# A change to a kernel

A Trainium2 kernel in raw Bass. Each change is traced through the code before it is run; then its result is given, and at the end why.

## The inputs

From the reference program:

~~~python
kernel_name = 'mk_seq_postln_d4_jaxref_r8_6b11e8'
~~~

The reference program's inputs, by name, type and shape:

~~~text
L0_attn_x: float32 [4, 512, 128]
L0_attn_time_decay: float32 [128, 1]
L0_attn_time_first: float32 [128, 1]
L0_attn_time_mix: float32 [1, 1, 128]
L0_attn_Wk: float32 [128, 128]
L0_attn_Wv: float32 [128, 128]
L0_attn_Wr: float32 [128, 128]
L0_attn_Wo: float32 [128, 128]
L0_ffn_W: float32 [8, 128, 128]
L0_ffn_b: float32 [8, 128]
L0_ffn_logits: float32 [8]
L0_ffn_u: float32 [8]
L1_attn_Wq: float32 [8, 8]
L1_attn_Wk: float32 [8, 8]
L1_attn_Wv: float32 [8, 8]
L1_attn_W_out: float32 [128, 128]
L1_attn_b_out: float32 [128]
L1_ffn_gate_w: float32 [8, 128]
L1_ffn_gate_b: float32 [8]
L1_ffn_w1: float32 [8, 128, 176]
L1_ffn_b1: float32 [8, 176]
L1_ffn_w3: float32 [8, 128, 176]
L1_ffn_b3: float32 [8, 176]
L1_ffn_w2: float32 [8, 176, 128]
L1_ffn_b2: float32 [8, 128]
L1_ffn_sw1: float32 [128, 176]
L1_ffn_sb1: float32 [176]
L1_ffn_sw3: float32 [128, 176]
L1_ffn_sb3: float32 [176]
L1_ffn_sw2: float32 [176, 128]
L1_ffn_sb2: float32 [128]
L2_attn_wq: float32 [128, 128]
L2_attn_wk: float32 [128, 128]
L2_attn_wv: float32 [128, 128]
L2_attn_wo: float32 [128, 128]
L2_ffn_ln1_w: float32 [128]
L2_ffn_ln2_w: float32 [128]
L2_ffn_wqkv: float32 [192, 128]
L2_ffn_wo: float32 [128, 128]
L2_ffn_gate_w: float32 [8, 128]
L2_ffn_w13: float32 [8, 512, 128]
L2_ffn_w2: float32 [8, 128, 256]
L3_attn_Wq: float32 [128, 128]
L3_attn_bq: float32 [128]
L3_attn_Wk: float32 [128, 32]
L3_attn_bk: float32 [32]
L3_attn_Wv: float32 [128, 32]
L3_attn_bv: float32 [32]
L3_attn_Wo: float32 [128, 128]
L3_attn_bo: float32 [128]
L3_attn_slopes: float32 [16]
L3_ffn_ln1_g: float32 [128]
L3_ffn_ln1_b: float32 [128]
L3_ffn_w1: float32 [512, 128]
L3_ffn_b1: float32 [512]
L3_ffn_ln2_g: float32 [512]
L3_ffn_ln2_b: float32 [512]
L3_ffn_w2: float32 [128, 512]
L3_ffn_b2: float32 [128]
~~~

## The kernel

This version passes the check below. Parts that the changes do not touch are left out, as marked.

~~~python
from contextlib import ExitStack
import numpy as np
import concourse.bass as bass
from concourse import mybir
F32 = mybir.dt.float32
BF16 = mybir.dt.bfloat16
ALU = mybir.AluOpType
ACT = mybir.ActivationFunctionType
AX_X = mybir.AxisListType.X
AX_XY = mybir.AxisListType.XY
P = 128
NB = 4
T = 512
NT = T // P
H = 16
HD = P // H
GH = 4
NG = H // GH
PARTS = 3
STACK = HD * PARTS * PARTS
# ... lines 21 to 33 left out
NORM_BASE = [sum(NB * len(NORMS[q]) for q in range(p)) for p in range(9)]
LAYERS = [
    dict(phase=L1_ATTN, kv=H, scale=P ** -0.5, causal=False, rope=None, alibi=False),
    dict(phase=L2_ATTN, kv=H, scale=HD ** -0.5, causal=True, rope=0, alibi=False),
    dict(phase=L2_GQA, kv=NG, scale=HD ** -0.5, causal=True, rope=1, alibi=False),
    dict(phase=L3_ATTN, kv=NG, scale=1.0, causal=True, rope=None, alibi=True),
]
PREP_USES = [5 if c["rope"] is not None else 3 for c in LAYERS]
PREP_BASE = [sum(NB * n for n in PREP_USES[:i]) for i in range(4)]
CHAINS = [(0,), (1, 2), (3,)]
_WHOLE = [(t, [j]) for t in range(NT) for j in range(GH)]
_CAUSAL = [(t, [j]) for t in range(2) for j in range(GH)] + [(2, [0, 1]), (2, [2, 3]), (3, [0, 1, 2, 3])]
ST_ITEMS = [_CAUSAL if c["causal"] else _WHOLE for c in LAYERS]
S_ITEMS = [[(NT - 1 - t, js) for t, js in _CAUSAL] if c["causal"] else _WHOLE for c in LAYERS]
NI = [len(x) for x in S_ITEMS]
ITEM_BASE = [sum(NB * NG * n for n in NI[:i]) for i in range(4)]
# ... lines 50 to 55 left out
def kt_end(L, kt):
    return max(i for i, (t, _) in enumerate(ST_ITEMS[L]) if t == kt) + 1
def neighbours(L, b, g):
    chain = next(c for c in CHAINS if L in c)
    at = chain.index(L)
    before = chain[at - 1] if at else None
    after = chain[at + 1] if at + 1 < len(chain) else None
    is_first, is_last = isinstance(b, int) and b == 0, isinstance(b, int) and b == NB - 1
    last_block = None if is_first and before is None else (before, NB - 1) if is_first else (L, b - 1)
    next_block = None if is_last and after is None else (after, 0) if is_last else (L, b + 1)
    prev = (L, b, g - 1) if g else last_block and (*last_block, NG - 1)
    follow = (L, b, g + 1) if g < NG - 1 else next_block and (*next_block, 0)
    ahead = (L, b, g + 2) if g < 2 else next_block and (*next_block, g - 2)
    return prev, follow, ahead, next_block if g == 0 else None, last_block
NORM_BESIDE, LINEAR_SUM_BESIDE, LINEAR_NORM_BESIDE = 1, 6, 8
XT_BESIDE, LINEAR_BESIDE, LINEAR_XT_BESIDE = 3, 4, 11
SHIFT_BESIDE = 7
AFTER = {L1_MOE: 1, L2_MOE: 3}
PE_START = {L1_MOE: {0: 0, 1: 1, 2: 2, 3: 3, 4: 4}, L2_MOE: {0: 0, 1: 1, 2: 2}}
DVE_START = {L1_MOE: {0: 0, 1: 1, 2: 2, 3: 3}, L2_MOE: {3: 2}}
ACT_START = {L1_MOE: {5: ["v"], 6: ["q0"], 7: ["q1"], 8: ["k0"], 9: ["k1"]}, L2_MOE: {1: ["q"], 2: ["k"], 6: ["q1"], 8: ["k1"]}}
PE_PREP = {True: {0: 0, 2: 1, 4: 2, 6: 3, 8: 4}, False: {0: 0, 2: 1, 4: 2}}
DVE_PREP = {True: {0: 0, 2: 1, 4: 2, 6: 3}, False: {5: 2}}
# ... lines 79 to 84 stand in the diff
EARLIER = dict(norm=(2, 1), stats2=(2, 1), norm2=(2, 3), xt=(2, 6), out=(2, 7))
GATED_FIRST = NB - 1
LOGITS_AT, GATES_AT = {2: 0, 4: 1, 9: 2}, 9
GATES_T_AT = {5: 0, 7: 1, 9: 2}
TERNARY_ABS_AT, TERNARY_SUM_AT, TERNARY_AT, SLOPES_AT = (2, 0), (2, 1), (2, 8), (3, 12)
LATE_LOGITS_AT, LATE_GATES_AT, LATE_T_AT = 8, 9, 11
GATED_BY = {0: L1_MOE, 2: L2_MOE}
BEFORE = {L1_MOE: 0, L2_MOE: 2}
MOE_CHUNKS = {L1_MOE: 13, L2_MOE: 16}
MOE_BASE = {L1_MOE: 0, L2_MOE: NB * 13}
W_COLS, _at = {}, 0
for _n, _w in [("l0_k", P), ("l0_v", P), ("l0_r", P), ("l0_o", P), ("l1_out", P),
               ("l2_q", P), ("l2_qs", P), ("l2_k", P), ("l2_ks", P), ("l2_v", P), ("l2_o", P),
               ("g_q", P), ("g_qs", P), ("g_k", 32), ("g_ks", 32), ("g_v", 32), ("g_o", P),
               ("l3_q", P), ("l3_k", 32), ("l3_v", 32), ("l3_o", P), ("l1_gate", E), ("l2_gate", E)]:
    W_COLS[_n] = (_at, _at + _w)
    _at += _w
# ... lines 102 to 136 left out
def at_least(eng, sem, count):
    if isinstance(count, int) and count <= 0:
        return
    eng.wait_ge(sem, count)
def build(nc, d):
    ctx = ExitStack()
    with ctx:
        def sb(name, shape, dt=F32):
            return ctx.enter_context(nc.sbuf_tensor(name, shape, dt))
        def sem(name):
            return ctx.enter_context(nc.semaphore(name))
# ... lines 148 to 158 left out
        identb = sb("identb", [P, P], BF16)
        maskb = sb("maskb", [P, P], BF16)
# ... lines 161 to 174 left out
        QS = sb("QS", [P, H, T], BF16)
        KS = sb("KS", [P, H, T], BF16)
        PQ = sb("PQ", [P, PARTS, T], BF16)
        PK = sb("PK", [P, PARTS, T], BF16)
        QF = sb("QF", [P, T])
        KF = sb("KF", [P, T])
# ... lines 181 to 186 left out
        PT = [sb(f"PT{i}", [P, GH, T]) for i in range(2)]
        M = [sb(f"M{i}", [P, NT * GH]) for i in range(2)]
        MR = sb("MR", [P, NT * GH])
        MS = [sb(f"MS{i}", [P, NT, PARTS, GH], BF16) for i in range(2)]
        MSB = [sb(f"MSB{i}", [PARTS * GH, T], BF16) for i in range(2)]
        OT = sb("OT", [P, T])
        OR = sb("OR", [P, NT * GH])
# ... lines 194 to 217 left out
        GWP = sb("GWP", [P, NB * NT, PARTS, NGATE], BF16)
        rev = sb("rev", [P, E])
        sel0 = sb("sel0", [P, 12, E])
        A1 = [PT[0][:, 0, :], PT[0][:, 1, :]]
        U1 = [PT[0][:, 2, :], PT[0][:, 3, :]]
        S1 = [sb(f"S1{i}", [P, T])[:, :] for i in range(2)]
        H1 = [PT[1][:, i, :] for i in range(NT)] + [sb("H4", [P, T])[:, :]]
        XM0, XM, KM, KE = (PT[0][:, i, :] for i in range(4))
        SG, KV, RWKV = (PT[1][:, i, :] for i in range(3))
        cols0 = sb("cols0", [P, 4])
        HG = PT[0]
        HT2 = PT[1]
# ... lines 230 to 235 left out
        LD_1 = 16 * (4 + 3 * H + 4)
        ld_c, ld_w0 = sem("load_first"), sem("load_l0_weights")
        ld_x, ld_0, ld_w, ld_1, ld_m1, ld_m2, ld_f = (sem("load_" + n) for n in
                                                      ("x", "l0", "weights", "l1", "moe1", "moe2", "ffn"))
        pool_const = sem("pool_const")
        pool_passed, pe_passed = sem("pool_passed"), sem("pe_passed")
        y_ready, y_added, var_ready, rstd_ready, normed, x_saved, xt_ready, xt_evac, out_done = (sem(n) for n in (
            "pe_y", "dve_y_added", "dve_var", "pool_rstd", "dve_normed", "pool_x_saved", "pe_xt", "act_xt", "dma_out"))
        z_sem, z2_sem, sel_ready, xm0_ready, xm_ready, kvr_ready, km_ready, ke_ready, rwkv_ready, y0_done = (sem(n) for n in (
            "act_z", "dve_z", "dve_sel", "pool_xm0", "dve_xm", "pe_kvr", "dve_km", "act_ke", "dve_rwkv", "pe_l0_done"))
        c0a, c0b, sg_ready = sem("act_cols0"), sem("dve_cols0"), sem("act_sigmoid")
        kv_ready = sem("dve_kv")
        (proj_ready, prep_evac, parts_ready, parts_stored, v_placed, s_ready, max_done, m_split, mt_ready, m_evac,
         st_ready, exp_done, pv_done, o_evac, ot_ready, o_normed, ao_ready, ao_evac, xts_ready, alibi_rows) = (sem(n) for n in (
             "pe_proj", "prep_evac", "pool_parts", "dma_parts", "pool_v", "pe_scores", "dve_max", "dve_shift",
             "pe_shift", "act_shift", "pe_scores_t", "act_exp", "pe_pv", "act_o", "pe_o_t", "dve_o", "pe_ao", "act_ao",
             "pool_xts", "dma_alibi"))
# ... lines 253 to 258 stand in the diff
         h_ready, yc_done) = (sem(n) for n in (
             "pe_logits", "dve_gmax", "act_gexp", "dve_gates", "pe_gates_t", "act_gates_t", "pool_rwb", "pe_ab", "act_a", "dve_u",
             "act_silu", "dve_h", "pe_chunk"))
        (qs_ready, qm_ready, fu_ready, fb_ready, fg_ready, fv_ready, fr_ready, fn_ready, ft_ready, ft_evac) = (sem(n) for n in (
            "dve_absum", "pe_absum", "pe_up", "dve_up", "act_gelu", "dve_fvar", "pool_frstd", "dve_fnorm", "pe_ft", "act_ft"))
        scr_q = nc.dram_tensor("scr_q", [H * STACK * T], BF16, kind="Internal").ap().tensor
        scr_k = nc.dram_tensor("scr_k", [H * STACK * T], BF16, kind="Internal").ap().tensor
        def wc(name):
            return WC[:, W_COLS[name][0]:W_COLS[name][1]]
        def cc(name, i=0, rows=P):
            return CC[0:rows, C_COLS[name][0] + i:C_COLS[name][0] + i + 1]
        def rc(name):
            return RC[:, R_COLS[name][0]:R_COLS[name][1]]
        def blk(t, b):
            return t[:, b * T:(b + 1) * T] if isinstance(b, int) else t[:, bass.ds(b * T, T)]
        def tiles(ap, n=NT):
            return ap.rearrange("p (a b) -> p a b", a=n)
        Y = bank[6]
# ... lines 277 to 284 left out
        def prep_uses(L):
            return ["q", "qs", "k", "ks", "v"] if LAYERS[L]["rope"] is not None else ["q", "k", "v"]
        def U(L, b, g):
            return (b + NB * L) * NG + g
        def half(L, b, g):
            return (b + NB * L) * 2 + g // 2
        def item(L, b, g, i=0):
            return (b * NG + g) * NI[L] + (ITEM_BASE[L] + i)
        def sequence(L, unit, Fori):
            for g in range(NG):
                unit(L, 0, g)
            with Fori(1, NB - 1) as b:
                for g in range(NG):
                    unit(L, b, g)
            for g in range(NG):
                unit(L, NB - 1, g)
        def xt_bank(p, b):
            here = p in (L1_ATTN, L2_ATTN, L2_GQA, L3_ATTN) and not (is_last(b) and p != L2_ATTN)
            return bank[6] if here else bank[7]
        def prep_bank(L, b, what):
            if isinstance(b, int) and b == 0 and starts_chain(L):
                return bank[3 + "qkv".index(what)] if L == 0 else bank[7]
            return bank[6]
        def gate_part(p, part):
            return (0 if p == L1_MOE else 2) + part
        def gate_tiles(part):
            return slice(GATED_FIRST * NT, NB * NT) if part else slice(0, GATED_FIRST * NT)
        def starts_chain(L):
            return any(L == c[0] for c in CHAINS)
        def ends_chain(L):
            return any(L == c[-1] for c in CHAINS)
        def q_from(L, t):
# ... lines 317 to 322 stand in the diff
        def _(sp):
            xT = d["xT"].rearrange("c (b t) -> c b t", b=NB)
            sp.dma_start(CC[:, :], d["cols"]).then_inc(ld_c, 16)
            sp.dma_start(XTP[:, 0, 1:T + 1], xT[:, 0, :]).then_inc(ld_c, 16)
            sp.dma_start(WC[:, 0:4 * P], d["wpack"][:, 0:4 * P]).then_inc(ld_w0, 16)
            sp.dma_start(RC[:, :], d["rows"].partition_broadcast(P)).then_inc(ld_0, 16)
            sp.dma_start(XTP[:, 1:NB, 1:T + 1], xT[:, 1:NB, :]).then_inc(ld_x, 16)
            sp.dma_start(W0[:, :, :], d["L0_ffn_W"].rearrange("n d e -> d n e")).then_inc(ld_0, 16)
            sp.dma_start(ident[:, :], d["ident"]).then_inc(ld_x, 16)
            sp.dma_start(tiles(X[:, :], NB * NT), d["L0_attn_x"].rearrange("b (t p) c -> p (b t) c", p=P)).then_inc(ld_x, 16)
            sp.dma_start(WC[:, 4 * P:W_TOTAL], d["wpack"][:, 4 * P:W_TOTAL]).then_inc(ld_w, 16)
            sp.dma_start(QS[STACK:P, :, :], d["qpad"]).then_inc(ld_1, 16)
            sp.dma_start(KS[STACK:P, :, :], d["kpad"]).then_inc(ld_1, 16)
            sp.dma_start(identb[:, :], d["identb"]).then_inc(ld_1, 16)
            sp.dma_start(maskb[:, :], d["maskb"]).then_inc(ld_1, 16)
            sp.wait_ge(pool_const, 1)
            for i, n in enumerate(("l1_wq", "l1_wk", "l1_wv")):
                for h in range(H):
                    sp.dma_start(WQKV1[h * HD:(h + 1) * HD, i, h * HD:(h + 1) * HD], d[n]).then_inc(ld_1, 16)
# ... lines 342 to 352 left out
            def store_parts(L, b):
                B = b + NB * L
                nk = LAYERS[L]["kv"] * HD
                for g in range(NG):
                    at_least(sp, stack_landed[g], B * 32)
                at_least(sp, parts_ready, B * 2 + 1)
                for j in range(PARTS):
                    sp.dma_start(bass.AP(tensor=scr_q, offset=j * T, ap=[[9 * T, P], [3 * T, 3], [1, T]]),
                                 PQ[:, :, :]).then_inc(parts_stored, 16)
                at_least(sp, parts_ready, B * 2 + 2)
                for i in range(PARTS):
                    sp.dma_start(bass.AP(tensor=scr_k, offset=3 * i * T, ap=[[9 * T, nk], [T, 3], [1, T]]),
                                 PK[0:nk, :, :]).then_inc(parts_stored, 16)
                at_least(sp, parts_stored, (B + 1) * 96)
            def load_stack(L, b, g):
                if not (L == 0 and isinstance(b, int) and b == 0):
                    if isinstance(b, int) and b == 0:
                        sp.wait_ge(st_ready, item(L - 1, NB - 1, g, NI[L - 1]))
                    else:
                        sp.wait_ge(st_ready, item(L, b - 1, g, NI[L]))
                sp.dma_start(QS[0:STACK, g * GH:(g + 1) * GH, :],
                             bass.AP(tensor=scr_q, offset=g * GH * STACK * T, ap=[[T, STACK], [STACK * T, GH], [1, T]])
                             ).then_inc(stack_landed[g], 16)
                n = GH if LAYERS[L]["kv"] == H else 1
                sp.dma_start(KS[0:STACK, g * n:(g + 1) * n, :],
                             bass.AP(tensor=scr_k, offset=g * n * STACK * T, ap=[[T, STACK], [STACK * T, n], [1, T]])
                             ).then_inc(stack_landed[g], 16)
            def load_shift(L, b, g):
                at_least(sp, m_evac, U(L, b, g) + 1)
                for i in range(PARTS):
                    sp.dma_start(QS[ROWS_SHIFT + i:ROWS_SHIFT + i + 1, g * GH:(g + 1) * GH, :],
                                 MSB[g % 2][i * GH:(i + 1) * GH, :]).then_inc(shift_landed[g % 2], 16)
            def attention_sp(L):
                if LAYERS[L]["alibi"]:
                    sp.wait_ge(slope_ready, 1)
                    sp.wait_ge(st_ready, ITEM_BASE[L])
                    for i in range(PARTS):
                        for k in range(2):
                            r = STACK + 2 * i + k
                            sp.dma_start(QS[r:r + 1, :, :], slope_w[:, i, :]).then_inc(alibi_rows, 16)
                    sp.dma_start(KS[STACK:STACK + ALIBI, 0:NG, :], d["kpos"]).then_inc(alibi_rows, 16)
# ... lines 394 to 398 left out
                def unit(L, b, g):
                    prev, follow, ahead, prep, end = neighbours(L, b, g)
# ... lines 401 to 404 left out
                    if prep:
                        store_parts(*prep)
                        load_stack(*prep, 0)
                    elif g >= 2 and ahead:
                        load_stack(ahead[0], ahead[1], g - 1)
# ... lines 410 to 424 left out
        def _(pool):
            g = nc.gpsimd
            def wait(sem, count):
                at_least(pool, sem, count)
                if not isinstance(count, int):
                    pool.sem_inc(pool_passed, 1)
# ... lines 431 to 434 left out
            g.iota(rev[:, :], pattern=[[-1, E]], base=E, channel_multiplier=0, allow_small_or_imprecise_dtypes=True)
# ... lines 436 to 448 left out
            g.memset(VA[:, :, :, HD:HD + 1], 1.0)
            g.memset(RWT[:, :], 0.0).then_inc(pool_const, 1)
            pool.drain()
            def rstd(idx, eps):
                wait(var_ready, idx + 1)
# ... lines 454 to 456 left out
            def post_root(p, b):
                n0 = norm_index(p, b)
                if p == L2_GQA:
                    wait(var_ready, n0 + 1)
                    g.tensor_copy(blk(X1, b), YB[:, :, :].rearrange("p a b -> p (a b)")).then_inc(x_saved, 1)
                rstd(n0, LN_EPS)
            def post_save(p, b):
                pi = post_index(p, b)
                n0 = norm_index(p, b)
                if p in (L2_GQA, LAST):
                    return
                wait(normed, pi + 1) if len(NORMS[p]) == 1 else wait(var_ready, n0 + 2)
                if p in NEXT_BIAS:
                    if p == L0_MIX:
                        wait(sel_ready, 1)
                    bias = NEXT_BIAS[p]()
                    g.tensor_tensor(tiles(blk(X, b)), N1[:, :, :], bias.rearrange("p (a b) -> p a b", a=1).to_broadcast([P, NT, P]),
                                    ALU.add).then_inc(x_saved, 1)
                else:
                    g.tensor_copy(blk(X, b), N1[:, :, :].rearrange("p a b -> p (a b)")).then_inc(x_saved, 1)
                if len(NORMS[p]) == 2:
                    rstd(n0 + 1, LN_EPS)
            def post(p, b):
                post_root(p, b)
                post_save(p, b)
            def layer0_pool(b):
                if not is_last(b):
                    if is_first(b):
                        pool.wait_ge(ld_x, 48)
                    shifted(b + 1)
                if not is_first(b):
                    post(L0_MIX, b - 1)
# ... lines 489 to 513 stand in the diff
                wait(prep_evac, (b + 1) * PREP_USES[L] + PREP_BASE[L])
                wait(pv_done, (U(L, b, gg) - 3) * NT)
                g.tensor_copy(VA[:, :, gg * n:(gg + 1) * n, 0:HD],
                              VST[:, :, gg * n * HD:(gg + 1) * n * HD].rearrange("p t (h e) -> p t h e", e=HD)
                              ).then_inc(v_placed, 1)
            def shift(L, b, gg):
                m = M[gg % 2][:, :].rearrange("p (t j) -> p t j", j=GH)
                r = MR[:, :].rearrange("p (t j) -> p t j", j=GH)
                to = MS[gg % 2]
                wait(max_done, item(L, b, gg, NI[L]))
                wait(mt_ready, U(L, b, gg) - 1)
                g.tensor_copy(to[:, :, 0, :], m)
                pool.drain()
                g.tensor_tensor(r, m, to[:, :, 0, :], ALU.subtract)
                pool.drain()
                g.tensor_copy(to[:, :, 1, :], r)
                pool.drain()
                g.tensor_tensor(to[:, :, 2, :], r, to[:, :, 1, :], ALU.subtract).then_inc(m_split, 1)
            def start_pool(L):
                if L:
                    prep_pool(L, 0)
                for gg in range(3):
                    place_v(L, 0, gg)
            def attention_pool(L):
                p = LAYERS[L]["phase"]
                if starts_chain(L):
                    shift(L, 0, 0)
# ... lines 541 to 559 stand in the diff
            def moe_pool(p):
                def body(b):
                    if p == L1_MOE:
                        wait(gt_evac, b * 2 + 2)
                        wait(y_ready, b + NB * p)
                        g.tensor_copy(RWB[:, :], blk(RW9, b)).then_inc(rwb_ready, 1)
                    if not is_first(b):
                        post(p, b - 1)
                post(LAYERS[BEFORE[p]]["phase"], NB - 1)
                for_blocks(pool, body)
                start_pool(AFTER[p])
                post(p, NB - 1)
            for_inner_blocks(pool, layer0_pool)
            post(L0_MIX, NB - 1)
            post(L0_LINEAR, NB - 1)
            start_pool(0)
            attention_pool(0)
            moe_pool(L1_MOE)
# ... lines 578 to 581 left out
            def ffn_pool(b):
                wait(fv_ready, b + 1)
# ... lines 584 to 590 left out
        def _(act):
            a = nc.scalar
            def xt_out(p, b):
# ... lines 594 to 598 left out
                elif p == L2_GQA:
                    i = a.activation(dst, src, ACT.Copy, scale=cc("ln2_w"))
                elif p == L3_ATTN:
# ... lines 602 to 617 left out
            def layer0_act(b):
# ... lines 619 to 622 left out
                if not is_first(b):
                    xt_out(L0_MIX, b - 1)
                    if is_last(b):
                        for what in ("q", "k", "v", "q1", "k1"):
                            prep_act(0, 0, what)
                    xt_out(L0_LINEAR, b - 1)
            def prep_act(L, b, what):
                c = LAYERS[L]
                B = b + NB * L
                base = b * PREP_USES[L] + PREP_BASE[L]
                nk = c["kv"] * HD
                rope = c["rope"] is not None
                i = 0 if what[0] == "q" else 1
                f, parts, n = ((QF, PQ, P), (KF, PK, nk))[i]
                if what == "xts" and isinstance(b, int):
                    return
                if what == "xts":
                    act.wait_ge(xt_evac, post_index(c["phase"] - 1, b) + 1)
                    at_least(act, proj_ready, base)
                    a.activation(XTS[:, :], blk(XT, b), ACT.Copy).then_inc(xts_ready, 1)
                elif what == "v":
                    if c["alibi"]:
                        return
                    act.wait_ge(proj_ready, base + PREP_USES[L])
                    at_least(act, v_placed, B * NG)
                    a.activation(VST[:, :, 0:nk], tiles(prep_bank(L, b, "v")[:, :])[:, :, 0:nk], ACT.Copy).then_inc(prep_evac, 1)
                elif what in ("q", "k"):
                    act.wait_ge(proj_ready, base + i + 1)
                    at_least(act, parts_ready, B * 2 - 1 + i)
                    at_least(act, parts_stored, B * 96)
                    if c["alibi"]:
                        k = dict(func=ACT.Identity, scale=HD ** -0.5 if i == 0 else 1.0, bias=bqs[:, :] if i == 0 else cc("bk", rows=n))
                    else:
                        k = dict(func=ACT.Copy)
                    a.activation(parts[0:n, 0, :], prep_bank(L, b, what)[0:n, :], **k).then_inc(cast_done, 1)
                    a.activation(f[0:n, :], prep_bank(L, b, what)[0:n, :], **k).then_inc(prep_evac, 1)
                elif what[1] == "0":
                    act.wait_ge(rotated, b * 2 + (NB * 2 * (L - 1) + i + 1))
                    at_least(act, parts_stored, B * 96)
                    a.activation(parts[0:n, 0, :], f[0:n, :], ACT.Copy).then_inc(cast_done, 1)
                else:
                    act.wait_ge(rest_ready, B * 2 + i + 1)
                    a.activation(parts[0:n, 1, :], RA[0:n, i, :], ACT.Copy).then_inc(cast_done, 1)
            def m_out(L, b, g):
# ... lines 667 to 669 left out
                a.activation(MSB[g % 2][:, :], bank[7][0:PARTS * GH, 0:T // 2].bitcast(BF16), ACT.Copy).then_inc(m_evac, 1)
# ... lines 671 to 673 left out
            def ao_out(L, b):
                B = b + NB * L
                act.wait_ge(ao_ready, B + 1)
                at_least(act, y_ready, b + NB * LAYERS[L]["phase"])
                a.activation(AOT[:, :], bank[6][:, :], ACT.Copy).then_inc(ao_evac, 1)
            def attention_act(L):
                c = LAYERS[L]
                p = c["phase"]
# ... lines 682 to 684 left out
                def unit(L, b, g):
                    u = U(L, b, g)
                    prev, follow, ahead, prep, end = neighbours(L, b, g)
                    for i, (kt, js) in enumerate(ST_ITEMS[L]):
                        q0 = q_from(L, kt)
                        w = T - q0
                        act.wait_ge(st_ready, item(L, b, g, i) + 1)
                        at_least(act, pv_done, u * NT + kt - 1)
                        a.activation(PT[kt % 2][:, js[0]:js[-1] + 1, q0:T],
                                     tiles(bank[st_bank(L, g, i)][:, 0:w * len(js)], len(js)), ACT.Exp,
                                     scale=c["scale"]).then_inc(exp_done, 1)
                        if prep:
                            for what in places[LAYERS[prep[0]]["rope"] is not None].get(i, ()):
                                prep_act(*prep, what)
# ... lines 699 to 704 left out
                        if end and (g, i) == end_at(L, b)["out"]:
                            xt_out(LAYERS[end[0]]["phase"], end[1])
# ... lines 707 to 709 left out
                if ends_chain(L):
                    o_out(L, U(L, NB - 1, NG - 1), NG - 1)
# ... lines 712 to 715 left out
            def moe_act(p):
                L = BEFORE[p]
                n = MOE_CHUNKS[p]
                def body(b):
                    k0 = b * n + MOE_BASE[p]
                    for c in range(n):
# ... lines 722 to 730 left out
                        if is_first(b):
                            if c == 0:
                                ao_out(L, NB - 1)
                            if c == XT_OUT_AT:
                                xt_out(LAYERS[L]["phase"], NB - 1)
                            if c == LATE_GATES_AT:
                                gate_exp(p, 1)
                        elif c == XT_OUT_AT:
                            xt_out(p, b - 1)
                        if is_last(b):
                            for what in ACT_START[p].get(c, ()):
                                prep_act(AFTER[p], 0, what)
# ... lines 743 to 778 left out
        def _(dve):
# ... lines 780 to 846 left out
            def pick():
# ... lines 848 to 855 left out
                v.scalar_tensor_tensor(sel0[:, 7, :], sel0[:, 6, :], sel0[:, 4, 3:4], rev[:, :], ALU.is_ge, ALU.mult)
# ... lines 857 to 872 left out
            def layer0_dve(b):
# ... lines 874 to 884 left out
                for i, src in enumerate((KV, KE)):
# ... lines 886 to 913 left out
            def prep_dve(L, b, i):
                c = LAYERS[L]
                B = b + NB * L
                base = b * PREP_USES[L] + PREP_BASE[L]
                what = prep_uses(L)[i]
                nk = c["kv"] * HD
                if what == "v":
                    if c["alibi"]:
                        dve.wait_ge(proj_ready, base + i + 1)
                        at_least(dve, v_placed, B * NG)
                        v.tensor_tensor(VST[:, :, 0:nk], tiles(prep_bank(L, b, "v")[:, :])[:, :, 0:nk],
                                        rc("bv").rearrange("p (a b) -> p a b", a=1).to_broadcast([P, NT, nk]), ALU.add).then_inc(prep_evac, 1)
                elif c["rope"] is not None:
                    n, k = (P, 0) if what[0] == "q" else (nk, 1)
                    sw = len(what) == 2
                    dve.wait_ge(proj_ready, base + i + 1)
                    at_least(dve, parts_ready, B * 2 - 1 + k)
                    v.tensor_tensor((RB if sw else RA)[0:n, k, :], prep_bank(L, b, what)[0:n, :], tables[0:n, c["rope"], int(sw), :],
                                    ALU.mult).then_inc(prep_evac, 1)
            def reduce(L, b, g, i):
                t, js = S_ITEMS[L][i]
                kl = k_to(L, t)
                dve.wait_ge(s_ready, item(L, b, g, i) + 1)
                if i == 0:
                    at_least(dve, m_split, U(L, b, g) - 1)
                v.tensor_reduce(M[g % 2][:, t * GH + js[0]:t * GH + js[-1] + 1], tiles(bank[S_ORDER[L][i]][:, 0:kl * len(js)], len(js)),
                                AX_X, ALU.max, negate=True).then_inc(max_done, 1)
            def o_norm(L, b, g, u):
                dve.wait_ge(ot_ready, u + 1)
                o = bank[7][:, :].rearrange("p (t j e) -> p t j e", t=NT, j=GH)
                r = OR[:, :].rearrange("p (t j e) -> p t j e", t=NT, j=GH)
                v.reciprocal(r, o[:, :, :, HD:HD + 1])
                dve.drain()
                v.tensor_tensor(AO[:, :, g * 32:(g + 1) * 32].rearrange("p t (j e) -> p t j e", j=GH), o[:, :, :, 0:HD],
                                r.to_broadcast([P, NT, GH, HD]), ALU.mult).then_inc(o_normed, 1)
            def attention_dve(L):
                c = LAYERS[L]
                p = c["phase"]
# ... lines 952 to 964 left out
                def unit(L, b, g):
                    u = U(L, b, g)
                    prev, follow, ahead, prep, end = neighbours(L, b, g)
                    for i in range(NI[L]):
                        if ahead and i < NI[ahead[0]]:
                            reduce(*ahead, i)
                        if prep:
                            at = DVE_PREP[LAYERS[prep[0]]["rope"] is not None]
                            if i in at:
                                prep_dve(*prep, at[i])
                        if prev and i == O_NORM_AT:
                            o_norm(*prev, u - 1)
                        if end and (g, i) == Y_SUM_AT:
                            post_sum(LAYERS[end[0]]["phase"], end[1])
                        if end and (g, i) == Y_STATS_AT:
                            post_stats(LAYERS[end[0]]["phase"], end[1])
                        if end and (g, i) == end_at(L, b)["norm"]:
                            post_norm(LAYERS[end[0]]["phase"], end[1])
                        if end and (g, i) == end_at(L, b)["stats2"]:
                            post_stats2(LAYERS[end[0]]["phase"], end[1])
                        if end and (g, i) == end_at(L, b)["norm2"]:
                            post_norm2(LAYERS[end[0]]["phase"], end[1])
# ... lines 987 to 999 left out
                if ends_chain(L):
                    o_norm(L, NB - 1, NG - 1, U(L, NB - 1, NG - 1))
            def top(src, onehot, tmp, mx):
# ... lines 1003 to 1006 left out
                v.tensor_tensor(tmp, src, bc(mx), ALU.is_ge)
# ... lines 1008 to 1014 left out
            def gates(p, part):
# ... lines 1016 to 1019 left out
                parts = GWP[:, t, :, :]
# ... lines 1021 to 1054 left out
                v.tensor_copy(parts[:, :, 0, :], gw)
                dve.drain()
                v.tensor_tensor(gwr, gw, parts[:, :, 0, :], ALU.subtract)
                dve.drain()
                v.tensor_copy(parts[:, :, 1, :], gwr)
                dve.drain()
                v.tensor_tensor(parts[:, :, 2, :], gwr, parts[:, :, 1, :], ALU.subtract).then_inc(gw_ready, 1)
            def gates_out(p, b, src, parts=False):
                gi = 0 if p == L1_MOE else 1
                dve.wait_ge(gt_ready, (gi * NB + b) * 2 + (2 if parts else 1))
                if parts:
# ... lines 1066 to 1068 left out
            def moe_dve(p):
                n = MOE_CHUNKS[p]
                before = LAYERS[BEFORE[p]]["phase"]
# ... lines 1072 to 1109 left out
            def ternary():
# ... lines 1111 to 1118 left out
                for i, w in enumerate((FW1[:, :], w2)):
# ... lines 1120 to 1131 left out
            def slopes():
                dve.wait_ge(ld_f, 48)
                v.tensor_scalar(bqs[:, :], cc("bq"), HD ** -0.5, None, ALU.mult)
# ... lines 1135 to 1182 left out
        def _(pe):
            mm = nc.tensor.matmul
# ... lines 1185 to 1195 left out
            def y_out(lhs, w, b, p):
                for i in range(NT):
                    r = mm(Y[:, i * P:(i + 1) * P], lhs[:, i * P:(i + 1) * P], w, start=True, stop=True)
# ... lines 1199 to 1201 left out
            def kvr(b):
# ... lines 1203 to 1205 left out
                for i, n in enumerate(("l0_k", "l0_v", "l0_r")):
                    r = mm(bank[i][:, :], wc(n), XM, start=True, stop=True)
# ... lines 1208 to 1229 left out
            def prep_pe(L, b, i):
                c = LAYERS[L]
                B = b + NB * L
                base = b * PREP_USES[L] + PREP_BASE[L]
                what = prep_uses(L)[i]
                if prep_bank(L, b, what) in bank[6:]:
                    at_least(pe, prep_evac, base + i)
                if i == 0:
                    if prep_bank(L, b, what) is bank[7]:
                        pe.wait_ge(xt_evac, NB * c["phase"] - 2)
                    elif prep_bank(L, b, what) is bank[6]:
                        pe.wait_ge(xt_evac, b + NB * c["phase"] - 2)
                    else:
                        pe.wait_ge(xt_evac, post_index(L0_LINEAR, 0) + 1)
                w = attn_weights(L)[("q", "qs", "k", "ks", "v").index(what)]
                n = w.shape[1]
                if what == "v":
# ... lines 1247 to 1249 left out
                    for t in range(NT):
                        r = mm(prep_bank(L, b, what)[:, t * P:t * P + n], x[:, t * P:(t + 1) * P], w, start=True, stop=True)
                else:
                    if not isinstance(b, int) and n < P:
                        pe.sem_inc(pe_passed, 1)
                    r = mm(prep_bank(L, b, what)[0:n, :], w, blk(XT, b), start=True, stop=True)
                r.then_inc(proj_ready, 1)
            def score(L, b, g, i):
                t, js = S_ITEMS[L][i]
                causal = LAYERS[L]["causal"]
                kl = k_to(L, t)
                if i == 0:
                    pe.wait_ge(stack_landed[g], (b + NB * L + 1) * 32)
                    if LAYERS[L]["alibi"]:
                        pe.wait_ge(alibi_rows, 7 * 16)
                at_least(pe, max_done, item(L, b, g, i) + 1 - s_back(L, i))
                for n, j in enumerate(js):
                    s = bank[S_ORDER[L][i]][:, n * kl:(n + 1) * kl]
                    r = mm(s, QS[0:ROWS_SHIFT, g * GH + j, t * P:(t + 1) * P], KS[0:ROWS_SHIFT, kv_slot(L, g, j), 0:kl],
                           start=True, stop=not causal)
                    if causal:
                        r = mm(s[:, kl - P:kl], identb[:, :], maskb[:, :], start=False, stop=True)
# ... lines 1272 to 1286 stand in the diff
                u = U(L, b, g)
                q0 = q_from(L, kt)
# ... lines 1289 to 1295 stand in the diff
                r.then_inc(pv_done, 1)
            def shift_t(L, b, g):
                w = U(L, b, g)
                pe.wait_ge(m_split, w + 1)
                pe.wait_ge(o_normed, w - 1) if not isinstance(w, int) or w > 1 else None
                to = bank[7][0:PARTS * GH, 0:T // 2].bitcast(BF16)
                for t in range(NT):
                    r = tr(to[:, t * P:(t + 1) * P], MS[g % 2][:, t, :, :].rearrange("p a b -> p (a b)"), identb[:, :])
                r.then_inc(mt_ready, 1)
            def o_t(L, u, shifts, last=False):
                pe.wait_ge(o_evac, u + 1)
                pe.wait_ge(m_evac, shifts)
                if last:
                    pe.wait_ge(o_normed, u + 1)
                for t in range(NT):
                    r = tr(bank[7][:, t * P:(t + 1) * P], OT[:, t * P:(t + 1) * P], ident[:, :])
                r.then_inc(ot_ready, 1)
            def ao_t(L, b, preps):
                pe.wait_ge(o_normed, U(L, b, NG - 1) + 2)
# ... lines 1315 to 1318 left out
            def attention_pe(L):
                c = LAYERS[L]
                p = c["phase"]
# ... lines 1322 to 1339 left out
                def unit(L, b, g):
                    u = U(L, b, g)
                    prev, follow, ahead, prep, end = neighbours(L, b, g)
                    for i in range(NI[L]):
                        score_t(L, b, g, i)
                        if ahead:
                            score(*ahead, i)
                        if prep:
                            at = PE_PREP[LAYERS[prep[0]]["rope"] is not None]
                            if i in at:
                                prep_pe(*prep, at[i])
                        if prev and i == 1:
                            values(*prev, NT - 1)
                        for kt in range(NT - 1):
                            if i == min(kt_end(L, kt) + 1, NI[L] - 1):
                                values(L, b, g, kt)
# ... lines 1356 to 1359 left out
                        if end and g == 0 and i == AO_T_AT:
                            ao_t(*end, PREP_BASE[prep[0]] + (prep[1] + 1) * PREP_USES[prep[0]] if prep else PREP_BASE[L] + NB * PREP_USES[L])
                        if end and (g, i) == Y_AT:
                            pe.wait_ge(ao_evac, end[1] + NB * end[0] + 1)
                            y_out(AOT, attn_weights(end[0])[5], end[1], LAYERS[end[0]]["phase"])
                        if end and (g, i) == end_at(L, b)["xt"]:
                            xt(LAYERS[end[0]]["phase"], end[1], bank[6])
                        if L == 3 and is_last(b) and (g, i) == TERNARY_SUM_AT:
                            pe.wait_ge(qs_ready, 1)
                            pe.wait_ge(max_done, ITEM_BASE[L] + NB * NG * NI[L])
                            mm(bank[5][:, 0:2], ones[:, :], qa[:, 0, 0:2], start=True, stop=True).then_inc(qm_ready, 1)
# ... lines 1371 to 1377 left out
                if ends_chain(L):
                    values(L, NB - 1, NG - 1, NT - 1)
                    o_t(L, U(L, NB - 1, NG - 1), U(L, NB - 1, NG - 1) + 1, True)
            def last_ao(L):
                ao_t(L, NB - 1, NB * PREP_USES[L] + PREP_BASE[L])
            def last_y(L):
                pe.wait_ge(ao_evac, NB * L + NB)
                y_out(AOT, attn_weights(L)[5], NB - 1, LAYERS[L]["phase"])
            def scored(L):
                pe.wait_ge(exp_done, ITEM_BASE[L] + NB * NG * NI[L])
                pe.wait_ge(max_done, ITEM_BASE[L] + NB * NG * NI[L])
            def logits(p, b, to):
                pe.wait_ge(xt_evac, NB * (p - 1) + b + 1)
                first = 0 if b < GATED_FIRST else b
                if b == 0:
                    pe.wait_ge(max_done, ITEM_BASE[BEFORE[p]] + NB * NG * NI[BEFORE[p]])
                for i in range(b * NT, (b + 1) * NT):
                    at = (i - first * NT) * E
                    r = mm(to[:, at:at + E], XT[:, i * P:(i + 1) * P], wc("l1_gate" if p == L1_MOE else "l2_gate"), start=True, stop=True)
                if b >= GATED_FIRST - 1:
                    r.then_inc(lg_ready, 1)
            def gates_t(p, b, to, parts=False):
                gi = 0 if p == L1_MOE else 1
                pe.wait_ge(gw_ready, gate_part(p, b // GATED_FIRST) + 1)
                at_least(pe, gt_evac, (gi * NB + b) * 2 + (1 if parts else 0))
                for i in range(NT):
                    if parts:
                        r = tr(to[0:PARTS * NGATE, 0:T // 2].bitcast(BF16)[:, i * P:(i + 1) * P],
                               GWP[:, b * NT + i, :, :].rearrange("p a b -> p (a b)"), identb[:, :])
# ... lines 1407 to 1409 left out
            def moe_pe(p):
# ... lines 1411 to 1417 left out
                def up(b, c):
# ... lines 1419 to 1421 left out
                    mm(bank[c % 2][:, :], MW1[:, c * P:(c + 1) * P], blk(XT, b), start=True, stop=True)
                    mm(bank[2 + c % 2][:, :], MW3[:, c * P:(c + 1) * P], blk(XT, b), start=True, stop=True)
                    if c == 0 and is_last(b):
                        pe.wait_ge(gt_evac, (gi * NB + NB) * 2)
                    mm(bank[4 + c % 2][:, :], SEL[:, c, :], blk(RWT, b), start=True, stop=True).then_inc(ab_ready, 1)
                def down(b, c):
# ... lines 1428 to 1431 left out
                    for i in range(NT):
                        r = mm(Y[:, i * P:(i + 1) * P], H1[c % NH1[p]][:, i * P:(i + 1) * P], MW2[:, c, :], start=(c == 0 and i == 0),
                               stop=(p == L2_MOE and c == n - 1), skip_group_check=True)
                    r.then_inc(yc_done, 1)
                    if c == n - 1 and p == L1_MOE:
                        pe.wait_ge(rwb_ready, b + 1)
                        for i in range(NT):
                            r = mm(Y[:, i * P:(i + 1) * P], RWB[:, i * P:(i + 1) * P], MB2[:, :], start=False, stop=True, skip_group_check=True)
                        r.then_inc(y_ready, 1)
                    elif c == n - 1:
                        pe.drain().then_inc(y_ready, 1)
                def body(b):
                    first = isinstance(b, int) and b == 0
                    for c in range(n):
# ... lines 1446 to 1450 left out
                        elif c < SUM_AT:
                            pass
                        elif c == SUM_AT + 1:
                            down(b, 0)
                            down(b, 1)
                        elif c > SUM_AT + 1:
                            down(b, c - 2)
                        if first:
# ... lines 1459 to 1462 left out
                            if c == XT_AT:
                                xt(LAYERS[L]["phase"], NB - 1, bank[7])
# ... lines 1465 to 1468 left out
                        elif c == XT_AT:
# ... lines 1470 to 1495 left out
            def ffn_down(b):
                at_least(pe, y_added, b + NB * LAST)
                for c in range(4):
                    pe.wait_ge(ft_evac, b * 4 + c + 1)
                    for i in range(NT):
                        r = mm(Y[:, i * P:(i + 1) * P], HT2[:, c, i * P:(i + 1) * P], FW2[:, c, :], start=(c == 0 and i == 0), stop=(c == 3),
                               skip_group_check=True)
                r.then_inc(y_ready, 1)
            def ffn_pe(b):
# ... lines 1505 to 1511 left out
                for i in range(NT):
                    at_least(pe, fb_ready, b * NT + i + 1 - NT)
                    mm(bank[i][:, :], XTS[:, i * P:(i + 1) * P], FW1[:, :], start=True, stop=True).then_inc(fu_ready, 1)
# ... lines 1515 to 1523 left out
def _rotary(interleaved):
    freqs = np.float32(1.0) / np.float32(10000.0) ** (np.arange(0, HD, 2, dtype=np.float32) / np.float32(HD))
    angle = np.arange(T, dtype=np.float32)[None, :] * freqs[:, None].astype(np.float32)
    ch = np.arange(P) % HD
    f = ch // 2 if interleaved else ch % (HD // 2)
    sign = np.where((ch % 2 == 0) if interleaved else (ch < HD // 2), -1.0, 1.0).astype(np.float32)
    return np.stack([np.cos(angle)[f], np.sin(angle)[f] * sign[:, None]]).astype(np.float32)
def _swap(n, interleaved):
    ch = np.arange(n)
    return ch ^ 1 if interleaved else ch ^ (HD // 2)
def kernel(**inputs):
# ... lines 1535 to 1572 left out
    arrays["identb"] = np.eye(P).astype(bf)
    arrays["maskb"] = np.where(np.arange(P)[None, :] > np.arange(P)[:, None], MASKED, 0.0).astype(bf)
# ... lines 1575 to 1594 left out
    for i, (f, n) in enumerate(((f1, 9 * f1), (f2, E * f2))):
# ... lines 1596 to 1608 left out
    arrays["kpos"] = c(np.broadcast_to(np.tile(kp, (PARTS, 1))[:, None, :], (ALIBI, NG, T)))
# ... lines 1610 to 1615 left out
~~~

## The check

Each version is built for the chip and then run in the instruction-level simulator with its race detector on. The run must end, and the outputs must be finite and agree with the reference within bounds. A version can fail by a data race, a semaphore race, a deadlock, NaN or inf, wrong values, a read of memory that it has not written, or a refusal by the build. The simulator fills memory that was never written with NaN and refuses most reads of bytes that still belong to an earlier tile.

## Change 1, to the kernel above

~~~diff
--- before.py
+++ after.py
@@ -79,6 +79,8 @@
 ACT_PREP = {True: {0: ["xts"], 4: ["q0"], 6: ["q1"], 8: ["v", "k0"], 9: ["k1"]},
             False: {0: ["xts"], 1: ["q"], 3: ["k"], 4: ["q1"], 5: ["v"], 6: ["k1"]}}
 CASTS = {True: ["q0", "q1", "k0", "k1"], False: ["q", "k", "q1", "k1"]}
+POOL_PREP = {True: {1: ["q sum", "q rest"], 2: ["k sum", "q last", "k rest"], 4: ["k last"]},
+             False: {0: ["q rest"], 1: ["k rest", "q last"], 2: ["k last"]}}
 SHIFT_T_AT, O_OUT_AT, O_T_AT, O_NORM_AT, AO_T_AT, AO_OUT_AT = 3, 2, 6, 7, 9, 10
 Y_AT, Y_SUM_AT, Y_STATS_AT = (1, 1), (1, 3), (1, 5)
 LATER = dict(norm=(2, 2), stats2=(2, 4), norm2=(3, 2), xt=(3, 5), out=(3, 6))
@@ -253,6 +255,7 @@
         qm_used, tern_ready = sem("dve_absum_used"), sem("dve_ternary")
         slope_ready = sem("dve_slope")
         rotated, rest_ready, cast_done = sem("pool_rotated"), sem("pool_rest"), sem("act_cast")
+        masked = sem("pool_masked")
         stack_landed = [sem(f"dma_stack{g}") for g in range(NG)]
         shift_landed = [sem(f"dma_shift{i}") for i in range(2)]
         (lg_ready, gm_ready, ge_ready, gw_ready, gt_ready, gt_evac, rwb_ready, ab_ready, a_evac, u_ready, s1_ready,
@@ -317,6 +320,8 @@
             return t * P if LAYERS[L]["causal"] else 0
         def k_to(L, t):
             return (t + 1) * P if LAYERS[L]["causal"] else T
+        def masked_late(L):
+            return LAYERS[L]["causal"] and not LAYERS[L]["alibi"]
         def kv_slot(L, g, j):
             return g if LAYERS[L]["kv"] == NG else g * GH + j
         @block.sync
@@ -489,25 +494,38 @@
                     if is_last(b):
                         prep_pool(0, 0)
                     post(L0_LINEAR, b - 1)
-            def prep_pool(L, b):
+            def prep_step(L, b, what):
                 B = b + NB * L
                 c = LAYERS[L]
                 rope = c["rope"] is not None
                 base = b * PREP_USES[L] + PREP_BASE[L]
-                nk = c["kv"] * HD
-                for i, (f, parts, n) in enumerate(((QF, PQ, P), (KF, PK, nk))):
-                    x = "qk"[i]
+                x, step = what.split()
+                i = "qk".index(x)
+                f, parts, n = ((QF, PQ, P), (KF, PK, c["kv"] * HD))[i]
+                if step == "sum":
                     if rope:
                         wait(prep_evac, base + 2 * i + 2)
                         g.tensor_tensor(f[0:n, :], RA[0:n, i, :], RB[0:n, i, :], ALU.add).then_inc(rotated, 1)
                         pool.drain()
-                    else:
+                elif step == "rest":
+                    if not rope:
                         wait(prep_evac, base + i + 1)
                     wait(cast_done, B * 4 + 1 + CASTS[rope].index(x + "0" if rope else x))
                     g.tensor_tensor(RA[0:n, i, :], f[0:n, :], parts[0:n, 0, :], ALU.subtract).then_inc(rest_ready, 1)
+                else:
                     wait(cast_done, B * 4 + 1 + CASTS[rope].index(x + "1"))
                     pool.drain()
                     g.tensor_tensor(parts[0:n, 2, :], RA[0:n, i, :], parts[0:n, 1, :], ALU.subtract).then_inc(parts_ready, 1)
+            def prep_pool(L, b):
+                for what in ("q sum", "q rest", "q last", "k sum", "k rest", "k last"):
+                    prep_step(L, b, what)
+            def mask(L, b, gg, kt):
+                if not masked_late(L):
+                    return
+                wait(exp_done, item(L, b, gg, kt_end(L, kt)))
+                diagonal = PT[kt % 2][:, :, kt * P:(kt + 1) * P]
+                g.affine_select(diagonal, diagonal, pattern=[[0, GH], [1, P]], compare_op=ALU.is_ge, fill=0.0, base=0,
+                                channel_multiplier=-1).then_inc(masked, 1)
             def place_v(L, b, gg):
                 c = LAYERS[L]
                 n = GH if c["kv"] == H else 1
@@ -541,19 +559,24 @@
                     shift(L, 0, 1)
                 def unit(L, b, gg):
                     prev, follow, ahead, prep, end = neighbours(L, b, gg)
+                    steps = POOL_PREP[LAYERS[prep[0]]["rope"] is not None] if prep else {}
                     if gg == 0:
                         place_v(L, b, 3)
-                    if prep:
-                        prep_pool(*prep)
-                    if gg == 1 and end:
-                        post_root(LAYERS[end[0]]["phase"], end[1])
-                    if gg == 2 and end:
-                        post_save(LAYERS[end[0]]["phase"], end[1])
-                    if gg == 2 and ahead:
-                        place_v(ahead[0], ahead[1], 0)
-                        place_v(ahead[0], ahead[1], 1)
-                    if gg == 3 and ahead:
-                        place_v(ahead[0], ahead[1], 2)
+                    for kt in range(NT):
+                        for what in steps.get(kt, ()):
+                            prep_step(*prep, what)
+                        mask(L, b, gg, kt)
+                        if gg == 1 and end and kt == 1:
+                            post_root(LAYERS[end[0]]["phase"], end[1])
+                        if gg == 2 and end and kt == 0:
+                            post_save(LAYERS[end[0]]["phase"], end[1])
+                        if gg == 2 and ahead and kt == 1:
+                            place_v(ahead[0], ahead[1], 0)
+                            place_v(ahead[0], ahead[1], 1)
+                        if gg == 3 and ahead and kt == 1:
+                            place_v(ahead[0], ahead[1], 2)
+                    for what in steps.get(NT, ()):
+                        prep_step(*prep, what)
                     if ahead:
                         shift(*ahead)
                 sequence(L, unit, pool.Fori)
@@ -1272,15 +1295,15 @@
                 r.then_inc(s_ready, 1)
             def score_t(L, b, g, i):
                 kt, js = ST_ITEMS[L][i]
-                causal = LAYERS[L]["causal"]
+                early = LAYERS[L]["causal"] and not masked_late(L)
                 w = T - q_from(L, kt)
                 if i == 0:
                     pe.wait_ge(shift_landed[g % 2], (half(L, b, g) + 1) * 48)
                 at_least(pe, exp_done, item(L, b, g, i) - 1)
                 for n, j in enumerate(js):
                     s = bank[st_bank(L, g, i)][:, n * w:(n + 1) * w]
-                    r = mm(s, KS[:, kv_slot(L, g, j), kt * P:(kt + 1) * P], QS[:, g * GH + j, T - w:T], start=True, stop=not causal)
-                    if causal:
+                    r = mm(s, KS[:, kv_slot(L, g, j), kt * P:(kt + 1) * P], QS[:, g * GH + j, T - w:T], start=True, stop=not early)
+                    if early:
                         r = mm(s[:, 0:P], maskb[:, :], identb[:, :], start=False, stop=True)
                 r.then_inc(st_ready, 1)
             def values(L, b, g, kt):
@@ -1289,7 +1312,10 @@
                 if kt == 0:
                     at_least(pe, o_evac, u)
                     pe.wait_ge(v_placed, u + 1)
-                pe.wait_ge(exp_done, item(L, b, g, kt_end(L, kt)))
+                if masked_late(L):
+                    pe.wait_ge(masked, (u - NB * NG) * NT + kt + 1)
+                else:
+                    pe.wait_ge(exp_done, item(L, b, g, kt_end(L, kt)))
                 for j in range(GH):
                     r = mm(bank[4][32 * j:32 * (j + 1), q0:T], VA[:, kt, kv_slot(L, g, j), :], PT[kt % 2][:, j, q0:T],
                            start=(kt == 0), stop=(kt == NT - 1))
~~~

### Trace

1. Hunks in order.
- Hunk 1: new table POOL_PREP, mapping kt to preparation steps.
- Hunk 2: new semaphore `masked`.
- Hunk 3: `masked_late(L)`, true for L=1 and L=2 only (L=0 is not causal, L=3 has alibi).
- Hunk 4: `prep_pool` split into `prep_step`; new `mask`, a Pool `affine_select` in place on PT[kt%2] columns kt*128..kt*128+127.
- Hunk 5: Pool `unit` reordered around a loop over kt.
- Hunk 6: `score_t` drops the maskb matmul for L=1,2.
- Hunk 7: `values` waits on `masked` for L=1,2.

2. Mask geometry. `score_t` gives partition = key kt*128+p and column = query. The view is [128, 4, 128]. The selected expression is 0*head + x - p with is_ge, so it keeps x >= p, query at or after key, and fills 0.0 elsewhere. The old additive mask removed key > query. Queries before kt*128 are never formed (q0 = kt*P), and those after the diagonal block need no mask. Is the denominator right? The ones column of VA multiplies the same masked PT in `values`, so masked terms leave both numerator and sum.

3. Could exp overflow above the diagonal? The shift is the maximum of the causal row, since `score` still adds maskb for the maximum. A future score can exceed it, giving an exponential above 1. Overflow needs a scaled gap near 88 with 8-wide heads scaled by HD**-0.5 on normalised inputs. The printed lines do not fix the weights, but such a gap is unlikely. The fill is a selection, so even a large value is dropped, not multiplied. A small risk stays.

4. Operand legality. PT is fp32 in SBUF and Pool is allowed there; PSUM is not touched. Input and output are the same view, partition for partition, so each Q7 core works on its own 16 partitions. With the maskb matmul gone, `stop=not early` gives start=True, stop=True for L=1,2, a closed group. For L=3 `early` is True and the old pair of matmuls remains.

5. Count of `masked`. One increment per (unit, kt), four per unit. First: L=1,b=0,g=0 has U=16, threshold (16-16)*4+0+1 = 1. Middle, loop b=1,g=2: U=22, kt=1 gives 24+2 = 26; six units (24) plus two masks is 26. Last of L=1: U=31, kt=3 gives 64; it is called from the first unit of L=2 with L=1 passed, and 16 units give 64. L=2 starts at 65 and ends at U=47: 128. The only incrementer is Pool, in order.

6. Data order on PT. Causal items are kt0: 0-3, kt1: 4-7, kt2: 8-9, kt3: 10, so kt_end is 4, 8, 10, 11. `wait(exp_done, item(..., kt_end))` covers all heads of the tile before the select reads. PE then waits for `masked`, carried on the select itself, and so also follows the exps, whose off-diagonal columns it reads. Is the next exp into the same buffer ordered after the select? ACT waits `pv_done >= u*NT+kt-1`: for kt=2 that is u*4+1, meaning values(0), which waited for mask 0. For kt=0 of the next unit it is (u+1)*4-1, meaning values(2). For kt=1 it is (u+1)*4, meaning values(3) of the previous unit. Each chain passes select, PE, ACT. The later MoE aliases of PT come behind the same last matmuls: `values(L, NB-1, NG-1, NT-1)` precedes the MoE matmuls in the PE stream, and the Trainium skill states that matmuls complete in program order.

7. Possible cycle in unit g=0 of L=1 or 2, where the prepared layer has rope. PE runs values(0) at i=5, values(1) at i=9, values(2) at i=10 and values(3) at i=1 of the next unit.
- Mask 0 needs exps 0-3. Before it Pool runs `place_v(L,b,3)`, which needs pv_done U(L,b,0)*4, so values(3) of the previous unit; that needs the previous mask 3, already issued earlier by Pool.
- kt=1: "q sum" needs two prep_evac (PE and DVE at i=2). "q rest" needs cast q0, which ACT does after exp 4 once `rotated` arrives. Exp 4 needs no mask of this unit. Then mask 1 needs exp 7; ACT's q1 after exp 6 needs `rest_ready`, already given.
- kt=2: "k sum" needs ks at i=6. PE passes i=5 since mask 0 is done. "q last" needs q1. "k rest" needs k0, after exp 8 and "v". Exp 8 needs values(0); "v" needs PE at i=8, before PE waits for mask 1 at i=9, and v_placed (b+1+NB*L)*4, met by the place_v at the head of this unit.
- Mask 2 needs exp 9. k1 follows exp 9 and needs "k rest", done before mask 2. Exp 10 needs values(1), so mask 1 only. Mask 3 then runs, and "k last" after it.
No step waits on a later one.

8. Shift for the unit after next now follows mask 3. PE's `shift_t` at i=3 of unit u, for u+1, needs the shift issued at the end of Pool unit u-1, behind mask (u-1,3), which needs only exps of u-1. DVE's `reduce(ahead,0)` asks m_split >= u+1, which comes from the end of Pool unit u-2. The `o_normed >= w-1` and `U+2` thresholds look one too high by the printed increments; they agree with each other if the unprinted lines hold one initial increment, and this change touches neither. SP's `store_parts` needs "k last", which waits on no later SP command.

9. Posts. `post_root` at g=1 after mask 1 needs var_ready from DVE at (1,5); PE reaches i=5 scores before any wait for a mask of this unit. `post_save` at g=2 after mask 0: with EARLIER, DVE blocks in norm2 at (2,3) until Pool's second rstd. Does mask 0 need anything behind that? It needs exp 3, hence score_t(3), which comes first in PE's i=3 body. No cycle. `end_at` is left out, but both tables close this way. The place_v calls at g=2 wait for pv_done U(L,b,1)*4 and U(L,b,2)*4, at g=3 for U(L,b,3)*4; each is reached at PE's i=1 of that same unit at the latest.

10. Reordered steps for L=0 and L=3: "q rest", "k rest", "q last", "k last". ACT casts q, k, q1, k1, matching CASTS; rest_ready counts q then k, parts_ready q then k. "k rest" writes RA[:,1], "q last" reads RA[:,0], and each "last" drains first. In the rope order, the drain after "k sum" separates its read of RA[:,1] from the overwrite by "k rest". The start-up `prep_pool` keeps the old sequence.

11. Symbolic waits. `mask` in the loop adds pool_passed increments; no printed line waits on that semaphore. The remaining doubts are that, the affine_select form and the size of unmasked scores. The riskiest new access is Pool's in-place write of PT between the exp and the matmul; it is closed by `pe.wait_ge(masked, (u - NB * NG) * NT + kt + 1)` together with ACT's pv_done wait. The forecast is a pass.

Verdict before the run: it passes the check (chance of passing: 87 in 100).

### Result

The version passed the check.

## Why change 1 passed

A near version produced NaN or inf:

~~~text
NonfiniteError: dt.float32@bank2_set:[[512, 128], [1, 512]]_acted has 5709 nonfinite elements, 8.71124267578125%
~~~

From that version to this one:

~~~diff
--- before.py
+++ after.py
@@ -321,4 +321,6 @@
         def k_to(L, t):
             return (t + 1) * P if LAYERS[L]["causal"] else T
+        def masked_late(L):
+            return LAYERS[L]["causal"] and not LAYERS[L]["alibi"]
         def kv_slot(L, g, j):
             return g if LAYERS[L]["kv"] == NG else g * GH + j
@@ -519,5 +521,5 @@
                     prep_step(L, b, what)
             def mask(L, b, gg, kt):
-                if not LAYERS[L]["causal"]:
+                if not masked_late(L):
                     return
                 wait(exp_done, item(L, b, gg, kt_end(L, kt)))
@@ -1294,4 +1296,5 @@
             def score_t(L, b, g, i):
                 kt, js = ST_ITEMS[L][i]
+                early = LAYERS[L]["causal"] and not masked_late(L)
                 w = T - q_from(L, kt)
                 if i == 0:
@@ -1300,5 +1303,7 @@
                 for n, j in enumerate(js):
                     s = bank[st_bank(L, g, i)][:, n * w:(n + 1) * w]
-                    r = mm(s, KS[:, kv_slot(L, g, j), kt * P:(kt + 1) * P], QS[:, g * GH + j, T - w:T], start=True, stop=True)
+                    r = mm(s, KS[:, kv_slot(L, g, j), kt * P:(kt + 1) * P], QS[:, g * GH + j, T - w:T], start=True, stop=not early)
+                    if early:
+                        r = mm(s[:, 0:P], maskb[:, :], identb[:, :], start=False, stop=True)
                 r.then_inc(st_ready, 1)
             def values(L, b, g, kt):
@@ -1308,5 +1313,5 @@
                     at_least(pe, o_evac, u)
                     pe.wait_ge(v_placed, u + 1)
-                if LAYERS[L]["causal"]:
+                if masked_late(L):
                     pe.wait_ge(masked, (u - NB * NG) * NT + kt + 1)
                 else:
~~~

The easiest place to break is the exponential that now runs before the mask. The shift comes from `score`, which still adds `maskb`, so it is the maximum over allowed keys only. A future key's score is unbounded by it, and `affine_select` acts only after `ACT.Exp`.

For L=1 and L=2, which have no position bias, every such value stayed finite in the checked run. L=3 has `scale=1.0` only because `prep_act` already scales its queries by `HD ** -0.5`; what sets it apart is its alibi rows, built from slopes and `kpos`. That bias likely rises toward future keys, on the side the causal maximum leaves out. `masked_late` excludes L=3, so `early` keeps its `mm(s[:, 0:P], maskb[:, :], identb[:, :], start=False, stop=True)` before the exponential.

The near version tested only `causal`, and so dropped that matmul for L=3 too. Its message reports 5709 nonfinite elements of 128 x 512 = 65536, 8.711%, in the activated view of `bank2`: the value fails at the exponential, before any select. That L=3 is the layer follows from the differing lines; the message does not name it. The deciding rule, that a nonfinite activation result fails at once, comes from the message. The order of the select itself is held by `masked` and ACT's `pv_done` wait.

On a chip. No chip run of this version is shown, and a pass in the simulator leaves that open.

The trace in hindsight. The forecast was right. Step 3 asked the deciding question, whether a future score can pass the causal maximum and overflow, and left "A small risk stays". Step 4 noted that L=3 keeps its matmul pair but did not connect this with alibi or with the overflow. Steps 5 to 9 recount correctly: thresholds 1, 26, 64 and 128, and `values` at i=5, 9, 10 and then 1. The pass settles the size of unmasked scores for L=1 and L=2 on the checked inputs, the form of `affine_select`, and the extra `pool_passed` increments. Steps 8 and 9 rested in part on left-out lines, the extra `o_normed` increment and `end_at`.

To carry over. When a causal mask moves from before an exponential to after it, check for each layer how far a masked score can exceed the shift, which covers allowed keys only. A position bias such as alibi needs its own check.
